# A change to a kernel

A Trainium2 kernel in raw Bass for eight cores. Each change is traced through the code before it is run; then its result is given, and at the end why.

## The inputs

From the reference program:

~~~python
kernel_name = 'mk_dlrm_tower_d1_rec_r8_51d1a9'
~~~

The reference program's inputs, by name, type and shape, before any split over the cores:

~~~text
dense_ctx: float32 [512, 16]
ids: int32 [512, 8]
tbl_0: float32 [1250, 1024]
tbl_1: float32 [1250, 1024]
tbl_2: float32 [1250, 1024]
tbl_3: float32 [1250, 1024]
tbl_4: float32 [12500, 1024]
tbl_5: float32 [1250, 1024]
tbl_6: float32 [1250, 1024]
tbl_7: float32 [1250, 1024]
W_top1: float32 [1040, 512]
b_top1: float32 [512]
W_top2: float32 [512, 256]
b_top2: float32 [256]
W_top3: float32 [256, 1]
L0_rec_Wn1: float32 [1024, 1024]
L0_rec_bn1: float32 [1024]
L0_rec_Wn2: float32 [1024, 1024]
L0_rec_bn2: float32 [1024]
L0_rec_Wa1: float32 [2048, 1024]
L0_rec_ba1: float32 [1024]
L0_rec_Wa2: float32 [1024, 1024]
L0_rec_ba2: float32 [1024]
L0_rec_Wo1: float32 [2048, 1024]
L0_rec_bo1: float32 [1024]
L0_rec_Wo2: float32 [1024, 1024]
L0_rec_bo2: float32 [1024]
L0_rec_not_idx: int32 [2]
L0_rec_and_pairs: int32 [2, 2]
L0_rec_or_pairs: int32 [1, 2]
~~~

## The kernel

This version passes the check below. Parts that the changes do not touch are left out, as marked.

~~~python
from contextlib import ExitStack
import concourse.bass as bass
from concourse import mybir
ALU = mybir.AluOpType
ACT = mybir.ActivationFunctionType
AX = mybir.AxisListType
F32 = mybir.dt.float32
F32R = mybir.dt.float32r
I32 = mybir.dt.int32
CORES = 8
P = 128
R = 512 // CORES
H = 1024
KT = H // P
KH = KT // 2
NF = 8
NPAIR = 6
NG = NF // 2
NE = NF + 2
D1, D2, DC = 512, 256, 16
BANK = 512
SQ = 32
HALVES = ((0, KH), (KH, KH))
QUARTERS = ((0, KH), (KT, KH), (KH, KH), (KT + KH, KH))
def by_rows(layer, parts):
    return [(layer, k, n, c, BANK) for k, n in parts for c in (0, BANK)]
UNITS = (by_rows("n1", HALVES) + by_rows("n2", HALVES) + by_rows("a1", QUARTERS) + by_rows("o1", QUARTERS)
# ... lines 28 to 33 left out
N_UNIT = len(UNITS)
FIRST = {name: [v[0] for v in UNITS].index(name) for name in ("n1", "n2", "a1", "o1", "a2", "o2", "t1", "t2")}
U_N1, U_N2, U_A1, U_O1, U_A2, U_O2, U_T1, U_T2 = FIRST.values()
SPLIT = [u for u in range(N_UNIT) if UNITS[u][0] not in ("t1", "t2")]
U_Z = (U_O2 + 2, U_O2 + 4, SPLIT[-1])
Z_PARTS = ((0, 4), (4, 2), (6, 2))
UNIT = KHUNIT = KH * BANK
RAW_RING = 9
HI_RING = 4
TOP_AT = 20
def split_no(u):
    return SPLIT.index(u)
def unit_columns(u):
    return UNITS[u][2] * UNITS[u][4]
B_N1, B_N2, B_A1, B_O1, B_A2, B_O2 = range(6)
SEL_N1, SEL_N2, SEL_A1, SEL_O1, SEL_Z = range(5)
N_SEL = 5
EXTRA_ROWS = 6
LO_AT = 32
EK = LO_AT + EXTRA_ROWS
X_W = H
X_TIMES = X_W
X_COLS = X_TIMES + 2 * N_SEL
TOP_K = DC + 1
T_1, T_2, T_IN = 0, D1, D1 + D2
T_COLS = T_IN + R
I_IDS = 0
I_OFFS = I_IDS + NG
I_FIELD = I_OFFS + NG
I_MINE = I_FIELD + NF
I_COLS = I_MINE + 1
C_IDENT, C_SUM = 0, P
C_FIELD_NO = C_SUM + R
C_SECOND = C_FIELD_NO + NF
C_W3 = C_SECOND + 1
C_COLS = C_W3 + D2 // P
WARM_UP = 36
def program(nc, table, ints, consts, extras, top, stream, out):
    V = table.shape[0]
    with ExitStack() as ctx:
        used = [(nc.sbuf_base + 63) // 64 * 64]
        def place(name, shape, dt, at=None):
            size = 4
            for n in shape[1:]:
                size *= n
            if at is None:
                at = used[0]
                used[0] += (size + 31) // 32 * 32
            return nc.alloc_sbuf_tensor_at(name, shape, dt, offset=at)
        def area(size):
            at = used[0]
            used[0] += size
            return at
# ... lines 87 to 96 left out
        rest = e_rows[0]
        or1 = place("or1", [P, 2, KT, 2, R], F32R)
        entries = place("entries", [P, KT, NE, R], F32)
        rows_a = place("rows_a", [P, H], F32)
        rows_b = place("rows_b", [P, H], F32, at_rows[2])
        t_rows = place("t_rows", [P, H], F32)
        at_st = area(3 * KT * 2 * R * 4)
        and2 = place("and2", [P, KT, 2, R], F32R, at_st)
        or2 = place("or2", [P, KT, 2, R], F32R, at_st + KT * 2 * R * 4)
        z = place("z", [P, KT, R], F32, at_st + 2 * KT * 2 * R * 4)
        extras_raw = place("extras_raw", [EK, X_COLS], F32, at_st)
        top_sb = place("top_sb", [TOP_K, T_COLS], F32)
        h1 = place("h1", [P, D1 // P, R], F32)
        h2 = place("h2", [P, D2 // P, R], F32)
        ex = place("ex", [EK, X_W], F32R)
        sel = place("sel", [EK, N_SEL, P], F32R)
        con = place("con", [P, C_COLS], F32)
        y_row = place("y_row", [1, R], F32)
        ints_i = place("ints_i", [P, I_COLS], I32)
        ints_f = place("ints_f", [P, I_COLS], F32)
        e_idx = place("e_idx", [P, NG], I32)
        slot_n0 = place("slot_n0", [P, NPAIR], F32)
        slot_n1 = place("slot_n1", [P, NPAIR], F32)
# ... lines 120 to 135 left out
        w_rest = place("w_rest", [P, NG], F32)
# ... lines 137 to 143 left out
        nc.sbuf_tensor("fence", [P, used[0] - nc.sbuf_base], mybir.dt.uint8).__enter__()
        acc = [ctx.enter_context(nc.psum_tensor(f"acc{i}", [P, H], F32)) for i in range(2)]
        tps = [ctx.enter_context(nc.psum_tensor(f"tps{i}", [P, KT, P], F32)) for i in range(2)]
        def halved(h):
            return slice(h * KH, (h + 1) * KH)
        sums = [[t[:, h * KH:h * KH + KH // 2, :].rearrange("p k (j b) -> p (k j) b", j=2) for h in range(2)] for t in tps]
        h1_ps = [acc[1][:, (f // 2) * BANK + f % 2 * R:(f // 2) * BANK + f % 2 * R + R] for f in range(D1 // P)]
        z_ps = [acc[0][:, 0:BANK], acc[0][:, BANK:BANK + BANK // 2], tps[0][:, KH:KH + 2, :].rearrange("p k c -> p (k c)")]
        z_tps = [tps[0][:, 0:2, :].rearrange("p k (j b) -> p (k j) b", j=2), tps[1][:, 0, :].rearrange("p (k b) -> p k b", k=2),
                 tps[0][:, 2, :].rearrange("p (k b) -> p k b", k=2)]
        h2_ps = [tps[1][:, KH, f * R:f * R + R] for f in range(D2 // P)]
        y_ps = tps[1][0:1, 1, 0:R]
        ident = con[:, C_IDENT:C_IDENT + P]
        half_sum = con[:, C_SUM:C_SUM + R]
        field_no = con[:, C_FIELD_NO:C_FIELD_NO + NF]
        pair_fields = ints_f[:, I_FIELD + 2:I_FIELD + NF]
        n0, n1 = ints_f[:, I_FIELD:I_FIELD + 1], ints_f[:, I_FIELD + 1:I_FIELD + 2]
        def sem(name):
            return ctx.enter_context(nc.semaphore(name))
        ints_in, consts_in, top_in = sem("ints_in"), sem("consts_in"), sem("top_in")
        extras_zero, extras_in = sem("extras_zero"), sem("extras_in")
        raw_in = [sem(f"raw_in{i}") for i in range(RAW_RING)]
        hi_set, lo_set, unit_used = sem("hi_set"), sem("lo_set"), sem("unit_used")
        extras_hi, extras_lo = sem("extras_hi"), sem("extras_lo")
        prep, idx_set, entry_set = sem("prep"), sem("idx_set"), sem("entry_set")
        rows_in = [sem(f"rows_in{g}") for g in range(NG)]
        rest_weights, rest_added = sem("rest_weights"), sem("rest_added")
        emb_tp, emb_set = sem("emb_tp"), [sem("emb_set0"), sem("emb_set1")]
        x_hi, x_lo = sem("x_hi"), sem("x_lo")
        n1_rows, hid_tp, hid_hi, hid_lo = sem("n1_rows"), sem("hid_tp"), sem("hid_hi"), sem("hid_lo")
        n2_rows, t_tp, t_set = sem("n2_rows"), sem("t_tp"), [sem("t_set0"), sem("t_set1")]
        slot_hi, slot_lo = sem("slot_hi"), sem("slot_lo")
        a1_rows, and_tp, and_hi, and_lo = sem("a1_rows"), sem("and_tp"), sem("and_hi"), sem("and_lo")
        o1_rows, or_tp, or_hi, or_lo = sem("o1_rows"), sem("or_tp"), sem("or_hi"), sem("or_lo")
        z_rows, z_tp, z_set = sem("z_rows"), sem("z_tp"), sem("z_set")
        h1_done, h1_set, h2_done, h2_set = sem("h1_done"), sem("h1_set"), sem("h2_done"), sem("h2_set")
        y_done, y_set, stored = sem("y_done"), sem("y_set"), sem("stored")
        HI, LO = 0, 1
        block = ctx.enter_context(nc.Block())
        @block.sync
        def _(sp):
            sp.dma_start(ints_i[:], ints).then_inc(ints_in, 16)
            at = 0
            for u in range(N_UNIT):
                n = unit_columns(u)
                if u in (1, 2):
                    sp.wait_ge(rows_in[u - 1], 16)
                if u >= RAW_RING:
                    sp.wait_ge(unit_used, u - RAW_RING + 1)
                sp.dma_start(w_raw[:, u % RAW_RING, 0:n],
                             stream[at:at + P * n].rearrange("(p c) -> p c", p=P)).then_inc(raw_in[u % RAW_RING], 16)
                at += P * n
                if u == TOP_AT:
                    sp.dma_start(top_sb[:], top).then_inc(top_in, 16)
            sp.wait_ge(stored, 16)
        @block.gpsimd
        def _(pool):
            pool.memset(extras_raw[0:LO_AT, :], 0.0).then_inc(extras_zero, 1)
            pool.wait_ge(idx_set, 1)
            for g in range(NG):
                pool.indirect_dma_start(e_rows[g][:], None, table, bass.IndirectOffsetOnAxis(ap=e_idx[:, g:g + 1], axis=0),
                                        bounds_check=V - 1, oob_is_err=False).then_inc(rows_in[g], 16)
        @block.tensor
        def _(pe):
            def bank(a, b):
                return acc[a][:, b * BANK:(b + 1) * BANK]
            def part_of(x, part, k0):
                return lambda i: x[:, part, k0 + i, :]
            def both_of(x, k0):
                return lambda i: x[:, k0 + i].rearrange("p j b -> p (j b)")
            def hi_pass(u, dst, x_of, stop=False):
                pe.wait_ge(hi_set, split_no(u) + 1)
                _, _, tiles, _, n = UNITS[u]
                for i in range(tiles):
                    ins = pe.matmul(dst, x_of(i), w_hi[:, split_no(u) % HI_RING, i * n:(i + 1) * n], start=False, stop=stop and i == tiles - 1)
                return ins
            def lo_pass(u, dst, x_of, stop=False):
                pe.wait_ge(lo_set, split_no(u) + 1)
                _, _, tiles, _, n = UNITS[u]
                for i in range(tiles):
                    ins = pe.matmul(dst, x_of(i), w_lo[:, u % RAW_RING, i * n:(i + 1) * n], start=False, stop=stop and i == tiles - 1)
                return ins
            def bias(dst, n, b, kind, start=True):
                pe.matmul(dst, sel[:, kind, :], ex[:, b * BANK:b * BANK + n], start=start, stop=False)
            def transposes(tp, rows, h, done):
                for k in range(h * KH, (h + 1) * KH):
                    ins = pe.transpose(tp[:, k, :], rows[:, k * P:(k + 1) * P], ident)
                ins.then_inc(done, 1)
            def summed_transposes(dst, rows, done):
                for k in range(KH):
                    ins = pe.matmul(dst[:, k, :], rows[:, k * P:(k + 1) * P], half_sum, start=True, stop=True)
                ins.then_inc(done, 1)
            def busy(n):
                for _ in range(n):
                    pe.transpose(tps[1][:, KT - 1, :], ident, ident)
            pe.wait_ge(consts_in, 16)
            busy(WARM_UP)
            for g in range(NG):
                pe.wait_ge(rows_in[g], 16)
                for h in range(2):
                    if g >= 2:
                        pe.wait_ge(emb_set[h], g - 1)
                    transposes(tps[g % 2], e_rows[g], h, emb_tp)
            pe.wait_ge(extras_lo, 1)
            for b in range(2):
                bias(bank(0, b), BANK, b, SEL_N1)
                bias(bank(1, b), BANK, b, SEL_N2)
            for i in range(4):
# ... lines 252 to 258 left out
                pe.wait_ge(x_lo, 2 * h + 2)
                hi_pass(u, bank(0, b), part_of(x, LO, h * KH), h == 1).then_inc(unit_used, 1)
            for i in range(4):
                u, h, b = U_N2 + i, i // 2, i % 2
# ... lines 263 to 273 left out
                pe.wait_ge(hid_lo, h + 1)
                hi_pass(u, bank(1, b), part_of(hid, LO, h * KH), h == 1).then_inc(unit_used, 1)
            for i in range(8):
                u, q, b = U_A1 + i, i // 2, i % 2
# ... lines 278 to 284 left out
                pe.wait_ge(slot_lo, 2 * q + 2)
                hi_pass(u, bank(0, b), part_of(xs, LO, k0), q == 3).then_inc(unit_used, 1)
            for b in range(2):
                bias(bank(1, b), BANK, b, SEL_O1)
            for i in range(8):
                u, q, b = U_O1 + i, i // 2, i % 2
                pe.wait_ge(slot_hi, 9 + q % 2)
                pe.wait_ge(slot_lo, 9 + q % 2)
                xs = both_of(or1[:, q % 2], q // 2 * KH)
                hi_pass(u, bank(1, b), xs)
                lo_pass(u, bank(1, b), xs, q == 3).then_inc(unit_used, 1)
                if i in (1, 2):
                    pe.wait_ge(a1_rows, i)
                    summed_transposes(sums[0][i - 1], rows_a[:, (i - 1) * BANK:i * BANK], and_tp)
            pe.matmul(z_ps[0], sel[:, SEL_Z, :], ex[:, 0:BANK], start=True, stop=False)
            pe.matmul(z_ps[1], sel[:, SEL_Z, :], ex[:, BANK:BANK + BANK // 2], start=True, stop=False)
            pe.wait_ge(and_lo, 2)
            pe.matmul(z_ps[2], sel[:, SEL_Z, :], ex[:, BANK + BANK // 2:H], start=True, stop=False)
            for i in range(4):
                u, h, b = U_A2 + i, i // 2, i % 2
                pe.wait_ge(and_hi, h + 1)
                pe.wait_ge(and_lo, h + 1)
                xs = both_of(and2, h * KH)
                if b == 0:
                    hi_pass(u, z_ps[0], xs)
                    lo_pass(u, z_ps[0], xs).then_inc(unit_used, 1)
                else:
                    pe.wait_ge(hi_set, split_no(u) + 1)
                    for k in range(KH):
                        for c in range(2):
                            at = k * BANK + c * BANK // 2
                            pe.matmul(z_ps[1 + c], xs(k), w_hi[:, split_no(u) % HI_RING, at:at + BANK // 2], start=False, stop=False)
                    pe.wait_ge(lo_set, split_no(u) + 1)
                    for k in range(KH):
                        for c in range(2):
                            at = k * BANK + c * BANK // 2
                            ins = pe.matmul(z_ps[1 + c], xs(k), w_lo[:, u % RAW_RING, at:at + BANK // 2], start=False, stop=False)
                    ins.then_inc(unit_used, 1)
                if i in (1, 2):
                    pe.wait_ge(o1_rows, i)
                    summed_transposes(sums[1][i - 1], rows_b[:, (i - 1) * BANK:i * BANK], or_tp)
            pe.wait_ge(top_in, 16)
            for f in range(D1 // P):
                pe.matmul(h1_ps[f], top_sb[:, T_1 + f * P:T_1 + (f + 1) * P], top_sb[:, T_IN:T_IN + R], start=f % 2 == 0, stop=False)
            def o2_unit(u):
                _, k0, tiles, c0, n = UNITS[u]
                pe.wait_ge(or_hi, k0 // KH + 1)
                pe.wait_ge(or_lo, k0 // KH + 1)
                part = 0 if c0 < BANK else 1 if c0 == BANK else 2
                hi_pass(u, z_ps[part], both_of(or2, k0))
                lo_pass(u, z_ps[part], both_of(or2, k0), u in U_Z).then_inc(unit_used, 1)
            def t1_unit(u):
                _, k0, tiles, _, _ = UNITS[u]
                pe.wait_ge(raw_in[u % RAW_RING], 16 * (u // RAW_RING + 1))
                for k in range(k0, k0 + tiles):
                    for f in range(D1 // P):
                        at = (k - k0) * D1 + f * P
                        ins = pe.matmul(h1_ps[f], w_raw[:, u % RAW_RING, at:at + P], z[:, k, :], start=False, stop=k == KT - 1 and f % 2 == 1)
                        if k == KT - 1 and f == 1:
                            ins.then_inc(h1_done, 1)
                return ins
            def z_transposes(part):
                k0, tiles = Z_PARTS[part]
                pe.wait_ge(z_rows, part + 1)
                for k in range(tiles):
                    ins = pe.matmul(z_tps[part][:, k, :], rows_a[:, (k0 + k) * P:(k0 + k + 1) * P], half_sum, start=True, stop=True)
                ins.then_inc(z_tp, 1)
# ... lines 352 to 369 left out
            for u in (U_T2, U_T2 + 1):
                pe.wait_ge(raw_in[u % RAW_RING], 16 * (u // RAW_RING + 1))
                pe.wait_ge(h1_set, u - U_T2 + 1)
                for i in range(2):
                    for f in range(D2 // P):
                        ins = pe.matmul(h2_ps[f], w_raw[:, u % RAW_RING, i * D2 + f * P:i * D2 + (f + 1) * P], h1[:, 2 * (u - U_T2) + i, :],
                                        start=False, stop=u == N_UNIT - 1 and i == 1 and f == D2 // P - 1)
            ins.then_inc(h2_done, 1)
            pe.wait_ge(h2_set, 1)
            for f in range(D2 // P):
                ins = pe.matmul(y_ps, con[:, C_W3 + f:C_W3 + f + 1], h2[:, f, :], start=f == 0, stop=f == D2 // P - 1)
            ins.then_inc(y_done, 1)
        @block.scalar
        def _(act):
            act.dma_start(con[:], consts).then_inc(consts_in, 16)
            act.dma_start(extras_raw[LO_AT:EK, :], extras).then_inc(extras_in, 16)
            act.wait_ge(extras_zero, 1)
            act.dma_start(extras_raw[0:EXTRA_ROWS, :], extras).then_inc(extras_in, 16)
            def weights_hi(u):
                act.wait_ge(raw_in[u % RAW_RING], 16 * (u // RAW_RING + 1))
                if split_no(u) >= HI_RING:
                    act.wait_ge(unit_used, SPLIT[split_no(u) - HI_RING] + 1)
                n = unit_columns(u)
                act.copy(w_hi[:, split_no(u) % HI_RING, 0:n], w_raw[:, u % RAW_RING, 0:n]).then_inc(hi_set, 1)
            def read_out(rows, a, b, func, after, ready):
                cols = slice(b * BANK, (b + 1) * BANK)
                act.wait_ge(unit_used, after)
                act.activation(rows[:, cols], acc[a][:, cols], func).then_inc(ready, 1)
            def entry_hi(dst, entry, tiles, ready):
                act.copy(dst, entries[:, tiles, bass.ds(entry, 1), :]).then_inc(ready, 1)
            def halves_of(x):
                return x[:, HI].rearrange("p k (j b) -> p k j b", j=2)
            act.wait_ge(extras_in, 32)
            act.copy(ex[:], extras_raw[:, 0:X_W])
            act.copy(sel[:].rearrange("p s (j b) -> p (s j) b", j=2),
                     extras_raw[:, X_TIMES:X_COLS].unsqueeze(2).broadcast_to([EK, 2 * N_SEL, R])).then_inc(extras_hi, 1)
            weights_hi(0)
            act.wait_ge(ints_in, 16)
            field = [act.value_load(ints_i[0:1, I_FIELD + j:I_FIELD + j + 1], min_val=0, max_val=NF - 1) for j in range(2)]
            act.wait_ge(entry_set, 1)
            slot = [act.value_load(slot_entry[0:1, s:s + 1], min_val=0, max_val=NE - 1) for s in range(NPAIR)]
            for g in range(NG):
                act.wait_ge(emb_tp, 2 * g + 1)
                act.copy(entries[:, halved(0), 2 * g:2 * g + 2, :].rearrange("p k j b -> p k (j b)"),
                         tps[g % 2][:, halved(0), :]).then_inc(emb_set[0], 1)
            for h in range(2):
                act.wait_ge(emb_set[h], NG)
                for j in range(2):
                    entry_hi(halves_of(x)[:, halved(h), j:j + 1, :], field[j], halved(h), x_hi)
                weights_hi(1 + h)
            act.wait_ge(emb_tp, 2)
            act.wait_ge(rest_weights, 1)
            act.activation(rest[:], rest[:], ACT.Copy, scale=w_rest[:, 0:1]).then_inc(rest_added, 1)
            weights_hi(3)
            weights_hi(4)
            read_out(rows_a, 0, 0, ACT.Relu, U_N1 + 3, n1_rows)
            weights_hi(5)
            act.wait_ge(hid_tp, 1)
            act.copy(hid[:, HI, halved(0), :], tps[0][:, halved(0), :]).then_inc(hid_hi, 1)
            read_out(rows_a, 0, 1, ACT.Relu, U_N1 + 4, n1_rows)
            weights_hi(6)
            weights_hi(7)
            act.wait_ge(hid_tp, 2)
            act.copy(hid[:, HI, halved(1), :], tps[0][:, halved(1), :]).then_inc(hid_hi, 1)
            weights_hi(8)
            weights_hi(9)
            read_out(t_rows, 1, 0, ACT.Tanh, U_N2 + 3, n2_rows)
            weights_hi(10)
            act.wait_ge(t_tp, 1)
            act.copy(entries[:, halved(0), NF:NE, :].rearrange("p k j b -> p k (j b)"), tps[1][:, halved(0), :]).then_inc(t_set[0], 1)
            act.wait_ge(t_set[0], 1)
            for j in range(2):
                entry_hi(halves_of(and1[0])[:, halved(0), j:j + 1, :], slot[2 * j], halved(0), slot_hi)
# ... lines 443 to 445 left out
            weights_hi(11)
            act.wait_ge(t_set[1], 1)
            for g in range(2):
                for j in range(2):
                    entry_hi(halves_of(and1[g])[:, halved(1), j:j + 1, :], slot[2 * j + g], halved(1), slot_hi)
                weights_hi(12 + g)
            for j in range(2):
                entry_hi(or1[:, j, :, HI:HI + 1, :], slot[4 + j], slice(0, KT), slot_hi)
                weights_hi(14 + j)
            weights_hi(16)
            weights_hi(17)
            for b in range(2):
                read_out(rows_a, 0, b, ACT.Relu, U_A1 + 7 + b, a1_rows)
                weights_hi(18 + b)
            for h in range(2):
                act.wait_ge(and_tp, h + 1)
                act.copy(and2[:, halved(h), HI, :], sums[0][h]).then_inc(and_hi, 1)
                weights_hi(20 + h)
            for u in range(22, U_A2 + 2):
                weights_hi(u)
            for b in range(2):
                if b == 0:
                    act.wait_ge(rest_added, NG)
                read_out(rows_b, 1, b, ACT.Copy, U_O1 + 7 + b, o1_rows)
                weights_hi(U_A2 + 2 + b)
            for h in range(2):
                act.wait_ge(or_tp, h + 1)
                act.activation(or2[:, halved(h), HI, :], sums[1][h], ACT.Relu).then_inc(or_hi, 1)
                weights_hi(U_O2 + h)
            for u in range(U_O2 + 2, U_T1):
                weights_hi(u)
            def z_copy(part):
                k0, tiles = Z_PARTS[part]
                act.wait_ge(z_tp, part + 1)
                act.copy(z[:, k0:k0 + tiles, :], z_tps[part]).then_inc(z_set, 1)
            z_copy(0)
            for u in range(U_T1 + 2, U_Z[2] + 1):
                weights_hi(u)
            z_copy(1)
            z_copy(2)
            for h in range(2):
                act.wait_ge(h1_done, h + 1)
                act.activation(h1[:, 2 * h:2 * h + 2, :], acc[1][:, h * BANK:h * BANK + 2 * R].rearrange("p (f b) -> p f b", f=2),
                               ACT.Relu).then_inc(h1_set, 1)
            act.wait_ge(h2_done, 1)
            act.activation(h2[:], tps[1][:, KH, :].rearrange("p (f b) -> p f b", f=2), ACT.Relu).then_inc(h2_set, 1)
            act.wait_ge(y_done, 1)
            act.copy(y_row[:], y_ps).then_inc(y_set, 1)
            act.wait_ge(y_set, 1)
            act.dma_start(out.rearrange("b o -> o b"), y_row[:]).then_inc(stored, 16)
        @block.vector
        def _(dve):
            links = [0]
            def link(ins):
                links[0] += 1
                ins.then_inc(prep, 1)
                dve.wait_ge(prep, links[0])
            def weights_lo(u):
                dve.wait_ge(hi_set, split_no(u) + 1)
                n = unit_columns(u)
                dve.tensor_tensor(w_lo[:, u % RAW_RING, 0:n], w_raw[:, u % RAW_RING, 0:n], w_hi[:, split_no(u) % HI_RING, 0:n].bitcast(F32),
                                  ALU.subtract).then_inc(lo_set, 1)
            def entry_lo(dst, hi, entry, tiles, ready):
                dve.tensor_tensor(dst, entries[:, tiles, bass.ds(entry, 1), :], hi.bitcast(F32), ALU.subtract).then_inc(ready, 1)
            def halves_of(x, part):
                return x[:, part].rearrange("p k (j b) -> p k j b", j=2)
            def add_rest(n):
                dve.wait_ge(rest_added, n)
                if n < NG:
                    dve.wait_ge(rows_in[n], 16)
                else:
                    dve.wait_ge(n2_rows, 2)
                rows, w = (e_rows[n], w_rest[:, n:n + 1]) if n < NG else (t_rows, w_t)
                dve.scalar_tensor_tensor(out=rest[:], in0=rows[:], scalar=w[:, 0:1], in1=rest[:],
                                         op0=ALU.mult, op1=ALU.add).then_inc(rest_added, 1)
            dve.wait_ge(ints_in, 16)
            dve.tensor_tensor(e_idx[:], ints_i[:, I_IDS:I_IDS + NG], ints_i[:, I_OFFS:I_OFFS + NG], ALU.add).then_inc(idx_set, 1)
            link(dve.tensor_copy(ints_f[:], ints_i[:]))
            dve.tensor_scalar(slot_n0[:], pair_fields, n0, None, ALU.is_equal)
# ... lines 525 to 550 left out
            by_pair = alone[:].rearrange("p (g j) -> p g j", j=2)
            dve.tensor_tensor(w_t[:], t_sum[:], t_once[:], ALU.mult)
            dve.tensor_copy(w_rest[0:R, :], by_pair[0:R, :, 0])
            dve.tensor_copy(w_rest[R:P, :], by_pair[R:P, :, 1]).then_inc(rest_weights, 1)
            dve.wait_ge(rest_weights, 1)
            field = [dve.value_load(ints_i[0:1, I_FIELD + j:I_FIELD + j + 1], min_val=0, max_val=NF - 1) for j in range(2)]
            dve.wait_ge(entry_set, 1)
            slot = [dve.value_load(slot_entry[0:1, s:s + 1], min_val=0, max_val=NE - 1) for s in range(NPAIR)]
            dve.wait_ge(extras_hi, 1)
            dve.tensor_tensor(ex[LO_AT:EK, :], extras_raw[LO_AT:EK, 0:X_W], ex[LO_AT:EK, :].bitcast(F32),
                              ALU.subtract).then_inc(extras_lo, 1)
            weights_lo(0)
            for g in range(NG):
                dve.wait_ge(emb_tp, 2 * g + 2)
                dve.tensor_copy(entries[:, halved(1), 2 * g:2 * g + 2, :].rearrange("p k j b -> p k (j b)"),
                                tps[g % 2][:, halved(1), :]).then_inc(emb_set[1], 1)
            for h in range(2):
                dve.wait_ge(emb_set[h], NG)
                for j in range(2):
                    dve.wait_ge(x_hi, 2 * h + j + 1)
                    entry_lo(halves_of(x, LO)[:, halved(h), j:j + 1, :], halves_of(x, HI)[:, halved(h), j:j + 1, :],
                             field[j], halved(h), x_lo)
                weights_lo(1 + h)
            weights_lo(3)
            add_rest(1)
            weights_lo(4)
            add_rest(2)
            weights_lo(5)
            dve.wait_ge(hid_hi, 1)
            dve.tensor_tensor(hid[:, LO, halved(0), :], tps[0][:, halved(0), :], hid[:, HI, halved(0), :].bitcast(F32),
                              ALU.subtract).then_inc(hid_lo, 1)
            weights_lo(6)
            add_rest(3)
            weights_lo(7)
            dve.wait_ge(hid_hi, 2)
            dve.tensor_tensor(hid[:, LO, halved(1), :], tps[0][:, halved(1), :], hid[:, HI, halved(1), :].bitcast(F32),
                              ALU.subtract).then_inc(hid_lo, 1)
            weights_lo(8)
            weights_lo(9)
            weights_lo(10)
            def and_lo_part(g, h):
                for j in range(2):
                    dve.wait_ge(slot_hi, 4 * h + 2 * g + j + 1)
                    entry_lo(halves_of(and1[g], LO)[:, halved(h), j:j + 1, :], halves_of(and1[g], HI)[:, halved(h), j:j + 1, :],
                             slot[2 * j + g], halved(h), slot_lo)
            and_lo_part(0, 0)
            and_lo_part(1, 0)
            dve.wait_ge(t_tp, 2)
            dve.tensor_copy(entries[:, halved(1), NF:NE, :].rearrange("p k j b -> p k (j b)"), tps[1][:, halved(1), :]).then_inc(t_set[1], 1)
            dve.wait_ge(t_set[1], 1)
            weights_lo(11)
            for g in range(2):
                and_lo_part(g, 1)
                weights_lo(12 + g)
            for j in range(2):
                dve.wait_ge(slot_hi, 9 + j)
                entry_lo(or1[:, j, :, LO:LO + 1, :], or1[:, j, :, HI:HI + 1, :], slot[4 + j], slice(0, KT), slot_lo)
                weights_lo(14 + j)
            for u in range(16, 20):
                weights_lo(u)
            for h in range(2):
                dve.wait_ge(and_hi, h + 1)
                dve.tensor_tensor(and2[:, halved(h), LO, :], sums[0][h], and2[:, halved(h), HI, :].bitcast(F32),
                                  ALU.subtract).then_inc(and_lo, 1)
                weights_lo(20 + h)
            weights_lo(22)
            add_rest(NG)
            for u in range(23, U_A2 + 4):
                weights_lo(u)
            for h in range(2):
                dve.wait_ge(or_hi, h + 1)
                dve.scalar_tensor_tensor(out=or2[:, halved(h), LO, :], in0=sums[1][h], scalar=0.0,
                                         in1=or2[:, halved(h), HI, :].bitcast(F32), op0=ALU.max, op1=ALU.subtract).then_inc(or_lo, 1)
                weights_lo(U_O2 + h)
            weights_lo(U_O2 + 2)
            weights_lo(U_O2 + 3)
            def z_read_out(part):
                k0, tiles = Z_PARTS[part]
                cols = slice(k0 * P, (k0 + tiles) * P)
                dve.wait_ge(unit_used, U_Z[part] + 1)
                dve.scalar_tensor_tensor(out=rows_a[:, cols], in0=z_ps[part], scalar=inv_count[:, 0:1], in1=rest[:, cols],
                                         op0=ALU.mult, op1=ALU.add).then_inc(z_rows, 1)
            dve.wait_ge(rest_added, NG + 1)
            z_read_out(0)
            weights_lo(U_O2 + 4)
# ... lines 636 to 639 left out
def kernel(**inputs):
# ... lines 641 to 644 left out
    tables = [a[f"tbl_{f}"] for f in range(NF)]
    offsets = np.cumsum([0] + [t.shape[0] for t in tables[:-1]])
    rec = {n: a["L0_rec_" + n] for n in ("Wn1", "bn1", "Wn2", "bn2", "Wa1", "ba1", "Wa2", "ba2", "Wo1", "bo1", "Wo2", "bo2")}
    fields = np.concatenate([a["L0_rec_not_idx"], a["L0_rec_and_pairs"].reshape(-1), a["L0_rec_or_pairs"].reshape(-1)])
    def by_place(v):
        return np.concatenate([v[:, 0::2], v[:, 1::2]], axis=0)
    second = np.repeat(np.arange(2), R)[:, None]
    consts = np.concatenate([np.eye(P), np.tile(np.eye(R), (2, 1)), np.tile(np.arange(NF), (P, 1)), second,
                             a["W_top3"].reshape(-1, P).T], axis=1).astype(np.float32)
    times = np.zeros((EXTRA_ROWS, N_SEL, 2), np.float32)
    for kind, row in ((SEL_N1, B_N1), (SEL_N2, B_N2), (SEL_A1, B_A1)):
        times[row, kind, :] = 1
    for kind, row, n in ((SEL_O1, B_O1, 1), (SEL_Z, B_A2, 2), (SEL_Z, B_O2, 1)):
        times[row, kind, 0] = n
    biases = np.zeros((EXTRA_ROWS, H), np.float32)
    for row, b in ((B_N1, rec["bn1"]), (B_N2, rec["bn2"]), (B_A1, rec["ba1"]), (B_O1, rec["bo1"]), (B_A2, rec["ba2"]),
                   (B_O2, rec["bo2"])):
        biases[row] = b
    top = np.zeros((TOP_K, T_IN), np.float32)
    top[:DC, T_1:T_1 + D1], top[DC, T_1:T_1 + D1], top[DC, T_2:T_2 + D2] = a["W_top1"][H:], a["b_top1"], a["b_top2"]
    weights = {"n1": rec["Wn1"], "n2": rec["Wn2"], "a1": rec["Wa1"], "o1": rec["Wo1"], "a2": rec["Wa2"], "o2": rec["Wo2"],
               "t1": a["W_top1"][:H], "t2": a["W_top2"]}
    parts = [weights[name][k * P:(k + n) * P, c:c + m].reshape(n, P, m).transpose(1, 0, 2).reshape(-1) for name, k, n, c, m in UNITS]
    shared = {
        "table": np.concatenate(tables), "consts": consts, "stream": np.concatenate(parts),
        "extras": np.concatenate([biases, times.reshape(EXTRA_ROWS, -1)], axis=1),
    }
    in_maps = []
    for c in range(CORES):
        rows = slice(c * R, (c + 1) * R)
        ids = a["ids"][rows]
        in_maps.append({
            **shared,
            "ints": np.concatenate([by_place(ids), by_place(np.tile(offsets, (R, 1))), np.tile(fields, (P, 1)),
                                    np.repeat(fields[:2], R)[:, None]], axis=1).astype(ids.dtype),
            "top": np.concatenate([top, np.concatenate([a["dense_ctx"][rows].T, np.ones((1, R), np.float32)])], axis=1),
        })
    nc = bacc.Bacc("TRN2", target_bir_lowering=False, num_devices=1)
    order = ("table", "ints", "consts", "extras", "top", "stream")
    args = [nc.dram_tensor(n, in_maps[0][n].shape, mybir.dt.from_np(in_maps[0][n].dtype), kind="ExternalInput").ap() for n in order]
    out = nc.dram_tensor("out", (R, 1), F32, kind="ExternalOutput").ap()
# ... lines 686 to 689 left out
~~~

## The check

Each version is built for the chip and then run in the instruction-level simulator with its race detector on. The run must end, and the outputs must be finite and agree with the reference within bounds. A version can fail by a data race, a semaphore race, a deadlock, NaN or inf, wrong values, a read of memory that it has not written, or a refusal by the build. The simulator fills memory that was never written with NaN and refuses most reads of bytes that still belong to an earlier tile.

## Change 1, to the kernel above

~~~diff
--- before.py
+++ after.py
@@ -48,12 +48,12 @@
 B_N1, B_N2, B_A1, B_O1, B_A2, B_O2 = range(6)
 SEL_N1, SEL_N2, SEL_A1, SEL_O1, SEL_Z = range(5)
 N_SEL = 5
-EXTRA_ROWS = 6
-LO_AT = 32
-EK = LO_AT + EXTRA_ROWS
+N_BIAS = 6
+EK = 2 * N_BIAS
 X_W = H
 X_TIMES = X_W
-X_COLS = X_TIMES + 2 * N_SEL
+X_LESS = X_TIMES + 2 * N_SEL
+X_COLS = X_LESS + 1
 TOP_K = DC + 1
 T_1, T_2, T_IN = 0, D1, D1 + D2
 T_COLS = T_IN + R
@@ -108,6 +108,7 @@
         top_sb = place("top_sb", [TOP_K, T_COLS], F32)
         h1 = place("h1", [P, D1 // P, R], F32)
         h2 = place("h2", [P, D2 // P, R], F32)
+        ex_hi = place("ex_hi", [EK, X_W], F32R)
         ex = place("ex", [EK, X_W], F32R)
         sel = place("sel", [EK, N_SEL, P], F32R)
         con = place("con", [P, C_COLS], F32)
@@ -147,12 +148,12 @@
         def halved(h):
             return slice(h * KH, (h + 1) * KH)
         sums = [[t[:, h * KH:h * KH + KH // 2, :].rearrange("p k (j b) -> p (k j) b", j=2) for h in range(2)] for t in tps]
-        h1_ps = [acc[1][:, (f // 2) * BANK + f % 2 * R:(f // 2) * BANK + f % 2 * R + R] for f in range(D1 // P)]
-        z_ps = [acc[0][:, 0:BANK], acc[0][:, BANK:BANK + BANK // 2], tps[0][:, KH:KH + 2, :].rearrange("p k c -> p (k c)")]
-        z_tps = [tps[0][:, 0:2, :].rearrange("p k (j b) -> p (k j) b", j=2), tps[1][:, 0, :].rearrange("p (k b) -> p k b", k=2),
+        h1_ps = [tps[1][:, f // 2 * KH, f % 2 * R:f % 2 * R + R] for f in range(D1 // P)]
+        z_ps = [acc[0][:, 0:BANK], acc[0][:, BANK:BANK + BANK // 2], acc[1][:, 0:BANK // 2]]
+        z_tps = [tps[0][:, 0:2, :].rearrange("p k (j b) -> p (k j) b", j=2), tps[0][:, KH, :].rearrange("p (k b) -> p k b", k=2),
                  tps[0][:, 2, :].rearrange("p (k b) -> p k b", k=2)]
-        h2_ps = [tps[1][:, KH, f * R:f * R + R] for f in range(D2 // P)]
-        y_ps = tps[1][0:1, 1, 0:R]
+        h2_ps = [acc[1][:, BANK + f * R:BANK + f * R + R] for f in range(D2 // P)]
+        y_ps = acc[1][0:1, BANK + P:BANK + P + R]
         ident = con[:, C_IDENT:C_IDENT + P]
         half_sum = con[:, C_SUM:C_SUM + R]
         field_no = con[:, C_FIELD_NO:C_FIELD_NO + NF]
@@ -161,14 +162,14 @@
         def sem(name):
             return ctx.enter_context(nc.semaphore(name))
         ints_in, consts_in, top_in = sem("ints_in"), sem("consts_in"), sem("top_in")
-        extras_zero, extras_in = sem("extras_zero"), sem("extras_in")
+        extras_in = sem("extras_in")
         raw_in = [sem(f"raw_in{i}") for i in range(RAW_RING)]
         hi_set, lo_set, unit_used = sem("hi_set"), sem("lo_set"), sem("unit_used")
         extras_hi, extras_lo = sem("extras_hi"), sem("extras_lo")
         prep, idx_set, entry_set = sem("prep"), sem("idx_set"), sem("entry_set")
         rows_in = [sem(f"rows_in{g}") for g in range(NG)]
         rest_weights, rest_added = sem("rest_weights"), sem("rest_added")
-        emb_tp, emb_set = sem("emb_tp"), [sem("emb_set0"), sem("emb_set1")]
+        emb_tp, emb_set, emb_late = sem("emb_tp"), [sem("emb_set0"), sem("emb_set1")], sem("emb_late")
         x_hi, x_lo = sem("x_hi"), sem("x_lo")
         n1_rows, hid_tp, hid_hi, hid_lo = sem("n1_rows"), sem("hid_tp"), sem("hid_hi"), sem("hid_lo")
         n2_rows, t_tp, t_set = sem("n2_rows"), sem("t_tp"), [sem("t_set0"), sem("t_set1")]
@@ -198,7 +199,6 @@
             sp.wait_ge(stored, 16)
         @block.gpsimd
         def _(pool):
-            pool.memset(extras_raw[0:LO_AT, :], 0.0).then_inc(extras_zero, 1)
             pool.wait_ge(idx_set, 1)
             for g in range(NG):
                 pool.indirect_dma_start(e_rows[g][:], None, table, bass.IndirectOffsetOnAxis(ap=e_idx[:, g:g + 1], axis=0),
@@ -296,10 +296,15 @@
                 if i in (1, 2):
                     pe.wait_ge(a1_rows, i)
                     summed_transposes(sums[0][i - 1], rows_a[:, (i - 1) * BANK:i * BANK], and_tp)
-            pe.matmul(z_ps[0], sel[:, SEL_Z, :], ex[:, 0:BANK], start=True, stop=False)
-            pe.matmul(z_ps[1], sel[:, SEL_Z, :], ex[:, BANK:BANK + BANK // 2], start=True, stop=False)
-            pe.wait_ge(and_lo, 2)
-            pe.matmul(z_ps[2], sel[:, SEL_Z, :], ex[:, BANK + BANK // 2:H], start=True, stop=False)
+                if i == 3:
+                    for c in range(2):
+                        pe.matmul(z_ps[c], sel[:, SEL_Z, :], ex[:, c * BANK:c * BANK + (BANK, BANK // 2)[c]], start=True, stop=False)
+                if i == 5:
+                    pe.wait_ge(top_in, 16)
+                    for h in range(2):
+                        pe.wait_ge(t_set[h], 1)
+                    for f in range(D1 // P):
+                        pe.matmul(h1_ps[f], top_sb[:, T_1 + f * P:T_1 + (f + 1) * P], top_sb[:, T_IN:T_IN + R], start=f % 2 == 0, stop=False)
             for i in range(4):
                 u, h, b = U_A2 + i, i // 2, i % 2
                 pe.wait_ge(and_hi, h + 1)
@@ -309,6 +314,9 @@
                     hi_pass(u, z_ps[0], xs)
                     lo_pass(u, z_ps[0], xs).then_inc(unit_used, 1)
                 else:
+                    if h == 0:
+                        pe.wait_ge(o1_rows, 1)
+                        pe.matmul(z_ps[2], sel[:, SEL_Z, :], ex[:, BANK + BANK // 2:H], start=True, stop=False)
                     pe.wait_ge(hi_set, split_no(u) + 1)
                     for k in range(KH):
                         for c in range(2):
@@ -321,11 +329,9 @@
                             ins = pe.matmul(z_ps[1 + c], xs(k), w_lo[:, u % RAW_RING, at:at + BANK // 2], start=False, stop=False)
                     ins.then_inc(unit_used, 1)
                 if i in (1, 2):
+                    pe.wait_ge(and_lo, 2)
                     pe.wait_ge(o1_rows, i)
-                    summed_transposes(sums[1][i - 1], rows_b[:, (i - 1) * BANK:i * BANK], or_tp)
-            pe.wait_ge(top_in, 16)
-            for f in range(D1 // P):
-                pe.matmul(h1_ps[f], top_sb[:, T_1 + f * P:T_1 + (f + 1) * P], top_sb[:, T_IN:T_IN + R], start=f % 2 == 0, stop=False)
+                    summed_transposes(sums[0][i - 1], rows_b[:, (i - 1) * BANK:i * BANK], or_tp)
             def o2_unit(u):
                 _, k0, tiles, c0, n = UNITS[u]
                 pe.wait_ge(or_hi, k0 // KH + 1)
@@ -382,9 +388,7 @@
         @block.scalar
         def _(act):
             act.dma_start(con[:], consts).then_inc(consts_in, 16)
-            act.dma_start(extras_raw[LO_AT:EK, :], extras).then_inc(extras_in, 16)
-            act.wait_ge(extras_zero, 1)
-            act.dma_start(extras_raw[0:EXTRA_ROWS, :], extras).then_inc(extras_in, 16)
+            act.dma_start(extras_raw[:], extras).then_inc(extras_in, 16)
             def weights_hi(u):
                 act.wait_ge(raw_in[u % RAW_RING], 16 * (u // RAW_RING + 1))
                 if split_no(u) >= HI_RING:
@@ -399,27 +403,29 @@
                 act.copy(dst, entries[:, tiles, bass.ds(entry, 1), :]).then_inc(ready, 1)
             def halves_of(x):
                 return x[:, HI].rearrange("p k (j b) -> p k j b", j=2)
-            act.wait_ge(extras_in, 32)
-            act.copy(ex[:], extras_raw[:, 0:X_W])
+            act.wait_ge(extras_in, 16)
+            act.copy(ex_hi[:], extras_raw[:, 0:X_W])
             act.copy(sel[:].rearrange("p s (j b) -> p (s j) b", j=2),
-                     extras_raw[:, X_TIMES:X_COLS].unsqueeze(2).broadcast_to([EK, 2 * N_SEL, R])).then_inc(extras_hi, 1)
+                     extras_raw[:, X_TIMES:X_LESS].unsqueeze(2).broadcast_to([EK, 2 * N_SEL, R])).then_inc(extras_hi, 1)
             weights_hi(0)
             act.wait_ge(ints_in, 16)
             field = [act.value_load(ints_i[0:1, I_FIELD + j:I_FIELD + j + 1], min_val=0, max_val=NF - 1) for j in range(2)]
             act.wait_ge(entry_set, 1)
             slot = [act.value_load(slot_entry[0:1, s:s + 1], min_val=0, max_val=NE - 1) for s in range(NPAIR)]
             for g in range(NG):
-                act.wait_ge(emb_tp, 2 * g + 1)
-                act.copy(entries[:, halved(0), 2 * g:2 * g + 2, :].rearrange("p k j b -> p k (j b)"),
-                         tps[g % 2][:, halved(0), :]).then_inc(emb_set[0], 1)
+                for h in range(2 if g < 2 else 1):
+                    act.wait_ge(emb_tp, 2 * g + h + 1)
+                    act.copy(entries[:, halved(h), 2 * g:2 * g + 2, :].rearrange("p k j b -> p k (j b)"),
+                             tps[g % 2][:, halved(h), :]).then_inc(emb_set[h], 1)
+                if g == 0:
+                    act.wait_ge(rest_weights, 1)
+                    act.activation(rest[:], rest[:], ACT.Copy, scale=w_rest[:, 0:1]).then_inc(rest_added, 1)
             for h in range(2):
-                act.wait_ge(emb_set[h], NG)
+                act.wait_ge(emb_set[h], (NG, 2)[h])
+                act.wait_ge(emb_late, 2 * h)
                 for j in range(2):
                     entry_hi(halves_of(x)[:, halved(h), j:j + 1, :], field[j], halved(h), x_hi)
                 weights_hi(1 + h)
-            act.wait_ge(emb_tp, 2)
-            act.wait_ge(rest_weights, 1)
-            act.activation(rest[:], rest[:], ACT.Copy, scale=w_rest[:, 0:1]).then_inc(rest_added, 1)
             weights_hi(3)
             weights_hi(4)
             read_out(rows_a, 0, 0, ACT.Relu, U_N1 + 3, n1_rows)
@@ -457,11 +463,12 @@
             for b in range(2):
                 read_out(rows_a, 0, b, ACT.Relu, U_A1 + 7 + b, a1_rows)
                 weights_hi(18 + b)
+            weights_hi(20)
             for h in range(2):
                 act.wait_ge(and_tp, h + 1)
                 act.copy(and2[:, halved(h), HI, :], sums[0][h]).then_inc(and_hi, 1)
-                weights_hi(20 + h)
-            for u in range(22, U_A2 + 2):
+                weights_hi(21 + h)
+            for u in range(23, U_A2 + 2):
                 weights_hi(u)
             for b in range(2):
                 if b == 0:
@@ -470,7 +477,7 @@
                 weights_hi(U_A2 + 2 + b)
             for h in range(2):
                 act.wait_ge(or_tp, h + 1)
-                act.activation(or2[:, halved(h), HI, :], sums[1][h], ACT.Relu).then_inc(or_hi, 1)
+                act.activation(or2[:, halved(h), HI, :], sums[0][h], ACT.Relu).then_inc(or_hi, 1)
                 weights_hi(U_O2 + h)
             for u in range(U_O2 + 2, U_T1):
                 weights_hi(u)
@@ -485,10 +492,10 @@
             z_copy(2)
             for h in range(2):
                 act.wait_ge(h1_done, h + 1)
-                act.activation(h1[:, 2 * h:2 * h + 2, :], acc[1][:, h * BANK:h * BANK + 2 * R].rearrange("p (f b) -> p f b", f=2),
+                act.activation(h1[:, 2 * h:2 * h + 2, :], tps[1][:, h * KH, :].rearrange("p (f b) -> p f b", f=2),
                                ACT.Relu).then_inc(h1_set, 1)
             act.wait_ge(h2_done, 1)
-            act.activation(h2[:], tps[1][:, KH, :].rearrange("p (f b) -> p f b", f=2), ACT.Relu).then_inc(h2_set, 1)
+            act.activation(h2[:], acc[1][:, BANK:BANK + P].rearrange("p (f b) -> p f b", f=2), ACT.Relu).then_inc(h2_set, 1)
             act.wait_ge(y_done, 1)
             act.copy(y_row[:], y_ps).then_inc(y_set, 1)
             act.wait_ge(y_set, 1)
@@ -557,30 +564,32 @@
             dve.wait_ge(entry_set, 1)
             slot = [dve.value_load(slot_entry[0:1, s:s + 1], min_val=0, max_val=NE - 1) for s in range(NPAIR)]
             dve.wait_ge(extras_hi, 1)
-            dve.tensor_tensor(ex[LO_AT:EK, :], extras_raw[LO_AT:EK, 0:X_W], ex[LO_AT:EK, :].bitcast(F32),
-                              ALU.subtract).then_inc(extras_lo, 1)
+            dve.scalar_tensor_tensor(out=ex[:], in0=ex_hi[:].bitcast(F32), scalar=extras_raw[:, X_LESS:X_LESS + 1],
+                                     in1=extras_raw[:, 0:X_W], op0=ALU.mult, op1=ALU.add).then_inc(extras_lo, 1)
             weights_lo(0)
-            for g in range(NG):
+            add_rest(1)
+            for g in range(2, NG):
                 dve.wait_ge(emb_tp, 2 * g + 2)
                 dve.tensor_copy(entries[:, halved(1), 2 * g:2 * g + 2, :].rearrange("p k j b -> p k (j b)"),
-                                tps[g % 2][:, halved(1), :]).then_inc(emb_set[1], 1)
+                                tps[g % 2][:, halved(1), :]).then_inc(emb_late, 1)
+                if g == 2:
+                    add_rest(2)
             for h in range(2):
-                dve.wait_ge(emb_set[h], NG)
+                dve.wait_ge(emb_set[h], (NG, 2)[h])
+                dve.wait_ge(emb_late, 2 * h)
                 for j in range(2):
                     dve.wait_ge(x_hi, 2 * h + j + 1)
                     entry_lo(halves_of(x, LO)[:, halved(h), j:j + 1, :], halves_of(x, HI)[:, halved(h), j:j + 1, :],
                              field[j], halved(h), x_lo)
                 weights_lo(1 + h)
             weights_lo(3)
-            add_rest(1)
+            add_rest(3)
             weights_lo(4)
-            add_rest(2)
             weights_lo(5)
             dve.wait_ge(hid_hi, 1)
             dve.tensor_tensor(hid[:, LO, halved(0), :], tps[0][:, halved(0), :], hid[:, HI, halved(0), :].bitcast(F32),
                               ALU.subtract).then_inc(hid_lo, 1)
             weights_lo(6)
-            add_rest(3)
             weights_lo(7)
             dve.wait_ge(hid_hi, 2)
             dve.tensor_tensor(hid[:, LO, halved(1), :], tps[0][:, halved(1), :], hid[:, HI, halved(1), :].bitcast(F32),
@@ -608,18 +617,18 @@
                 weights_lo(14 + j)
             for u in range(16, 20):
                 weights_lo(u)
+            weights_lo(20)
             for h in range(2):
                 dve.wait_ge(and_hi, h + 1)
                 dve.tensor_tensor(and2[:, halved(h), LO, :], sums[0][h], and2[:, halved(h), HI, :].bitcast(F32),
                                   ALU.subtract).then_inc(and_lo, 1)
-                weights_lo(20 + h)
-            weights_lo(22)
+                weights_lo(21 + h)
             add_rest(NG)
             for u in range(23, U_A2 + 4):
                 weights_lo(u)
             for h in range(2):
                 dve.wait_ge(or_hi, h + 1)
-                dve.scalar_tensor_tensor(out=or2[:, halved(h), LO, :], in0=sums[1][h], scalar=0.0,
+                dve.scalar_tensor_tensor(out=or2[:, halved(h), LO, :], in0=sums[0][h], scalar=0.0,
                                          in1=or2[:, halved(h), HI, :].bitcast(F32), op0=ALU.max, op1=ALU.subtract).then_inc(or_lo, 1)
                 weights_lo(U_O2 + h)
             weights_lo(U_O2 + 2)
@@ -651,12 +660,12 @@
     second = np.repeat(np.arange(2), R)[:, None]
     consts = np.concatenate([np.eye(P), np.tile(np.eye(R), (2, 1)), np.tile(np.arange(NF), (P, 1)), second,
                              a["W_top3"].reshape(-1, P).T], axis=1).astype(np.float32)
-    times = np.zeros((EXTRA_ROWS, N_SEL, 2), np.float32)
+    times = np.zeros((N_BIAS, N_SEL, 2), np.float32)
     for kind, row in ((SEL_N1, B_N1), (SEL_N2, B_N2), (SEL_A1, B_A1)):
         times[row, kind, :] = 1
     for kind, row, n in ((SEL_O1, B_O1, 1), (SEL_Z, B_A2, 2), (SEL_Z, B_O2, 1)):
         times[row, kind, 0] = n
-    biases = np.zeros((EXTRA_ROWS, H), np.float32)
+    biases = np.zeros((N_BIAS, H), np.float32)
     for row, b in ((B_N1, rec["bn1"]), (B_N2, rec["bn2"]), (B_A1, rec["ba1"]), (B_O1, rec["bo1"]), (B_A2, rec["ba2"]),
                    (B_O2, rec["bo2"])):
         biases[row] = b
@@ -667,7 +676,8 @@
     parts = [weights[name][k * P:(k + n) * P, c:c + m].reshape(n, P, m).transpose(1, 0, 2).reshape(-1) for name, k, n, c, m in UNITS]
     shared = {
         "table": np.concatenate(tables), "consts": consts, "stream": np.concatenate(parts),
-        "extras": np.concatenate([biases, times.reshape(EXTRA_ROWS, -1)], axis=1),
+        "extras": np.concatenate([np.tile(np.concatenate([biases, times.reshape(N_BIAS, -1)], axis=1), (2, 1)),
+                                  np.repeat([0, -1], N_BIAS)[:, None]], axis=1).astype(np.float32),
     }
     in_maps = []
     for c in range(CORES):
~~~

### Trace

1. Hunks in order.
   - Constants: `EK` 38 to 12, new `X_LESS`, `X_COLS` 1035.
   - New `ex_hi`, 4096 bytes per partition.
   - PSUM map: `h1_ps` to tps[1], both banks; `z_ps[2]` to acc[1] bank 0; `z_tps[1]` to tps[0] bank 1; `h2_ps` and `y_ps` to acc[1] bank 1.
   - Semaphores: `extras_zero` gone, `emb_late` new. The Pool memset is gone.
   - PE: the z biases, `h1_ps` starts and or-transposes move.
   - ACT: one extras DMA, `ex_hi` copy, embedding copies, early scaling of `rest`, unit order around 20 to 22, new PSUM sources.
   - DVE: `ex` from one `scalar_tensor_tensor`, `emb_late` copies, earlier `add_rest`, unit order, sums[0] for or2.
   - Host: the bias rows tiled twice, with a last column 0 or -1.

2. Extras. The host array is 12 rows of 1024 + 10 + 1 = 1035 columns, equal to `[EK, X_COLS]`. One DMA adds 16 and `act.wait_ge(extras_in, 16)` needs the full 16. With the memset gone, is any read byte unwritten? The DMA covers every row and column of `extras_raw[:]`, so none is.
   ACT writes all of `ex_hi`, then `sel` from `X_TIMES:X_LESS` (10 columns, 2 * N_SEL), with `extras_hi` on the second. ACT is strict FIFO, and DVE waits `extras_hi` 1.

3. `ex = ex_hi * less + raw`. Rows 0..5: 0 * hi + raw, rounded to F32R on write, the high part. Rows 6..11: raw - hi, the low part. `sel` rows 6..11 repeat the times, so the matmul adds hi + lo. The inputs start in quadrant 0, including the pointer scalar, so the Vector page's two-input quadrant hazard does not arise. The only writer of `ex` is this instruction, and PE waits `extras_lo` 1, which also follows `sel`.
   `extras_raw` takes 4140 bytes at `at_st`, so it covers and2 (8*2*64*4 = 4096... per element pair of `R` columns: 8 * 2 * 64 * 4 = 4096) and 44 bytes of or2. Those are written only after `and_tp` or `or_tp`, long after `extras_lo` was met by PE. No race.

4. Space. Growth is 4096 bytes. `w_raw`, `w_hi`, `w_lo`, `x`, `hid`, `and1` and `e_rows` are placed in lines left out, so the total cannot be formed. A small chance of a refusal stays.

5. Embedding copies. PE raises `emb_tp` to 2g+1 and 2g+2. ACT g=0: waits 1, copies tps[0] bank 0, `emb_set[0]`=1; waits 2, copies bank 1, `emb_set[1]`=1. g=1: waits 3 and 4, tps[1]; both sems 2. g=2,3: h=0 only, `emb_set[0]` 3 and 4. DVE g=2,3 waits `emb_tp` 6 and 8 and raises `emb_late` to 2.
   PE g=2 waits `emb_set[h]` 1 and g=3 waits 2; both counts come from ACT alone, so neither is ambiguous. Final waits are `(NG, 2)[h]` and `emb_late` 2*h. The h=0 wait is for 0, met at once. For h=1 both writers of `entries` are covered.
   Could a later transpose overwrite tps while DVE still reads g=3? PE must have `x_lo` 4 (`pe.wait_ge(x_lo, 2 * h + 2)`, h=1) first, which DVE raises after its `emb_late` wait. The later transposes into tps[1] sit in hidden lines after that loop. Closed for the printed lines.

6. `rest`. It is e_rows[0], scaled in place by ACT after its `emb_tp` 2 wait, so both PE transposes of it have finished. `rest_weights` comes from DVE before any wait on ACT's compute in the new order. DVE `add_rest(1)` waits `rest_added` 1; `add_rest(2)` waits 2 after the g=2 copy; `add_rest(3)` waits 3; the count is then 4. `add_rest(NG)` waits 4 and gives 5, equal to `rest_added, NG + 1`. Every increment is ordered by a wait on the preceding one.
   Cycle question: ACT g=0 needs PE transposes of rows 0 and `rest_weights` 1; PE g=2 needs `emb_set[1]` 1 from ACT, not from DVE. DVE held in `add_rest(1)` blocks nothing ACT needs there. No cycle.

7. z starts. At O1 i=3 (u=19) PE starts acc[0] banks 0 and 1. Their last readers are `read_out(rows_a, 0, b)`, and PE has waited `a1_rows` 1 at i=1 and 2 at i=2. Clean.
   At i=5, `h1_ps` starts: f=0 clears tps[1] bank 0, f=1 writes columns R.. with clear bits; f=2, f=3 do the same in bank 1. Readers of tps[1] were ACT (`t_set[0]`) and DVE (`t_set[1]`), both awaited. `top_in` is issued after u=20, which needs `unit_used` 12; PE has 22 there. No deadlock.

8. Does anything clear those bits before T1? Printed users of tps[1] after that point: none, since the or-sums, `z_tps[1]`, `h2_ps` and `y_ps` left it. `busy` writes tps[1] bank 1; its printed call is only the warm-up. Lines 352 to 369 are left out and could hold another call; nothing is concluded from them.

9. A2. i=1 waits `o1_rows` 1, then starts `z_ps[2]` in acc[1] bank 0, which ACT has read out. Can ACT get there without PE's u=25? ACT does units 23, 24, 25; `weights_hi(25)` needs `unit_used` SPLIT[21]+1 = 22; `read_out` b=0 needs 23 and `rest_added` 4. All come from O1 and earlier. Then unit 26 needs 23, `read_out` b=1 needs 24, unit 27 needs 24. PE at i=2 waits `o1_rows` 2: reachable.
   Before sums[0] is rewritten, PE waits `and_lo` 2; DVE raises it after `and_hi` 2, so ACT and DVE have both left banks 0 and 1. or_tp 1 then lets ACT read bank 0 while PE writes bank 1 at i=2. DVE reads half h after `or_hi` h+1; ACT is in the other bank.

10. Unit order. ACT: 18, 19, 20, then 21 and 22 after the halves, then 23 to 25. `weights_hi(20)` before `and_tp` 1 needs `unit_used` 17, given at O1 i=0, which needs nothing later. `weights_hi(21)` needs 18 and 22 needs 19, given at i=1 and i=2. DVE: 16..19, 20, 21, 22, 23..27, each once, matching `lo_set`. PE i=5 needs `lo_set` 22, after `and_hi` 1 only. Closed.

11. Tail. `z_tps[1]` in tps[0] bank 1: its write waits `z_rows` 2, and DVE reaches that after both or2 halves, which waited on `or_hi` 2. So the bank is free. `z_tps[2]` shares bank 0 with part 0 exactly as the old map did; the wait between `z_copy(0)` and that write is in left-out lines.
    `h2_ps` in acc[1] bank 1: PE waited `o1_rows` 2 in A2, before any hidden start. `z_ps[2]` is in bank 0, so DVE's read there cannot collide with h2 writes. h1 is read from tps[1] bank h: after f=1 at k=7 PE writes only bank 1, so ACT's h=0 read is free.
    `y_ps` at columns 128..191 of h2's bank clears bits only after `h2_set`; h2 was already read. `h2_ps` f=0,1 spans 0..127, matching `acc[1][:, BANK:BANK + P]`.

12. Weighing. The riskiest new access is the early `h1_ps` start in tps[1] and its survival through O2; it closes by the two `t_set` waits and by every printed later user leaving tps[1]. Residual doubts are the 4 KiB of SBUF and the hidden PE lines. No fault was found in the printed lines, so the forecast is a pass.

Verdict before the run: it passes the check (chance of passing: 82 in 100).

### Result

The version passed the check. It also gave the right result on a Trainium2 chip.

## Why change 1 passed

A near version failed with a semaphore race:

~~~text
SemaphoreRace: PE (I-281) waits for semaphore $129 emb_set1 >= 2, which can be met by Activation (I-1019) (incremented it to 2) and also by DVE (I-1403) (incremented it to 3): on hardware the wait may pass after either.
~~~

From that version to this one:

~~~diff
--- before.py
+++ after.py
@@ -170,5 +170,5 @@
         rows_in = [sem(f"rows_in{g}") for g in range(NG)]
         rest_weights, rest_added = sem("rest_weights"), sem("rest_added")
-        emb_tp, emb_set = sem("emb_tp"), [sem("emb_set0"), sem("emb_set1")]
+        emb_tp, emb_set, emb_late = sem("emb_tp"), [sem("emb_set0"), sem("emb_set1")], sem("emb_late")
         x_hi, x_lo = sem("x_hi"), sem("x_lo")
         n1_rows, hid_tp, hid_hi, hid_lo = sem("n1_rows"), sem("hid_tp"), sem("hid_hi"), sem("hid_lo")
@@ -422,5 +422,6 @@
                     act.activation(rest[:], rest[:], ACT.Copy, scale=w_rest[:, 0:1]).then_inc(rest_added, 1)
             for h in range(2):
-                act.wait_ge(emb_set[h], NG)
+                act.wait_ge(emb_set[h], (NG, 2)[h])
+                act.wait_ge(emb_late, 2 * h)
                 for j in range(2):
                     entry_hi(halves_of(x)[:, halved(h), j:j + 1, :], field[j], halved(h), x_hi)
@@ -571,9 +572,10 @@
                 dve.wait_ge(emb_tp, 2 * g + 2)
                 dve.tensor_copy(entries[:, halved(1), 2 * g:2 * g + 2, :].rearrange("p k j b -> p k (j b)"),
-                                tps[g % 2][:, halved(1), :]).then_inc(emb_set[1], 1)
+                                tps[g % 2][:, halved(1), :]).then_inc(emb_late, 1)
                 if g == 2:
                     add_rest(2)
             for h in range(2):
-                dve.wait_ge(emb_set[h], NG)
+                dve.wait_ge(emb_set[h], (NG, 2)[h])
+                dve.wait_ge(emb_late, 2 * h)
                 for j in range(2):
                     dve.wait_ge(x_hi, 2 * h + j + 1)
~~~

The place that could most easily have broken is the semaphore count behind the upper-half embedding copies, now split between two engines. ACT copies both halves for g=0 and g=1, and DVE copies the upper half for g=2 and g=3. PE waits `pe.wait_ge(emb_set[h], g - 1)`: 1 at g=2, 2 at g=3.

In the near version both engines raised `emb_set[1]`. DVE's g=2 copy waits only `emb_tp` 6, which PE raises after its wait for 1. Nothing orders that increment against ACT's g=1 increment or against PE's wait for 2. The message says this: `emb_set1 >= 2` "can be met by Activation" and "also by DVE". If DVE's increment came first, PE could overwrite the upper half of tps[1] before ACT had read it.

Here the line `tps[g % 2][:, halved(1), :]).then_inc(emb_late, 1)` leaves ACT as the sole source of `emb_set[1]`, so the value 2 means that ACT has done g=1. The later readers of `entries` wait for both parts through `(NG, 2)[h]` and `act.wait_ge(emb_late, 2 * h)`, with the same pair on DVE. The deciding rule, that one wait must not be open to an increment that it does not count and that is ordered neither after the wait nor after the increments it counts, fits the message.

The trace in hindsight. The forecast was right. Step 5 decided it: "both counts come from ACT alone, so neither is ambiguous". Step 3 recounts correctly: `and2` is `[P, KT, 2, R]`, 4096 bytes, so the 4140 bytes of `extras_raw` cover it and 44 bytes of or2, and the order it names holds. Steps 4, 5, 8 and 11 left doubts on left-out lines: total space, later uses of tps, another `busy` call, and the wait before `z_tps[2]`. The simulator pass settles these for the simulator; the reported correct chip run agrees.

To carry over. When the copies that free a PSUM buffer are divided between two engines, check for each wait on their semaphore whether an increment from the other engine that the wait does not count, ordered neither after the wait nor after the counted increments, could meet its value. If one could, give each engine its own semaphore and make every later reader of the whole buffer wait for both.
